# A change to a kernel

A Trainium2 kernel in raw Bass. Each change is traced through the code before it is run; then its result is given, and at the end why.

## The inputs

The reference program's inputs, by name, type and shape:

~~~text
x: float32 [2, 2048, 512]
ctx_1024: float32 [2, 77, 512]
L0_attn_Wq: float32 [512, 512]
L0_attn_Wk: float32 [512, 512]
L0_attn_Wv: float32 [512, 512]
L0_attn_Wo: float32 [512, 512]
L0_xattn_W_a: float32 [512, 512]
L0_xattn_W_p: float32 [100, 512]
L0_xattn_V_p: float32 [1, 100]
L0_ffn_rhs: float32 [512, 512]
~~~

## The kernel

This version passes the check below. Parts that the changes do not touch are left out, as marked.

~~~python
from contextlib import ExitStack
import concourse.bass as bass
from concourse import mybir
P = 128
ALU = mybir.AluOpType
ACT = mybir.ActivationFunctionType
F32 = mybir.dt.float32
F32R = mybir.dt.float32r
BF16 = mybir.dt.bfloat16
AX_X = mybir.AxisListType.X
AX_XY = mybir.AxisListType.XY
HEADS = 16
WINDOW = 2
INT8_MAX = 127.0
ROUND = 1.5 * 2.0 ** 23
OUTSIDE = -1.0e30
def decoder_kernel(nc, x, ctx_nat, ctx_T, wq, wk, wv, wo, wa_T, wp_T, v_p, rhs_T, rope, positions,
                   head_mask, identity, out):
    B, S, D = x.shape
    PH = wp_T.shape[2]
    CW = ctx_nat.shape[1]
    CP = ctx_T.shape[3]
    SQ = ctx_nat.shape[1] - 2 * WINDOW
    T = S // P
    NT = B * T
    DC = D // P
    HD = D // HEADS
    HP = HD // 2
    GR = D // HP
    HG = HEADS // DC
    GW = PH + CP
    x_t = x.rearrange("b (j p) d -> (b j) p d", p=P)
    out_t = out.rearrange("b (j p) d -> (b j) p d", p=P)
    with ExitStack() as ctx:
        def sb(name, shape, dt):
            return ctx.enter_context(nc.sbuf_tensor(name, shape, dt))
        def psum(name):
            return ctx.enter_context(nc.psum_tensor(name, [P, 512], F32))
        def sem(name):
            return ctx.enter_context(nc.semaphore(name))
        q_x = sb("q_x", [P, NT, D], F32)
        wqh = sb("wqh", [P, DC, D], F32R)
        wql = sb("wql", [P, DC, D], F32R)
        wkh = sb("wkh", [P, DC, D], F32R)
        wkl = sb("wkl", [P, DC, D], F32R)
        mh, ml = (wkh, wqh), (wkl, wql)
        wv_s = sb("wv_s", [P, DC, D], F32)
        wo_s = sb("wo_s", [P, DC, D], F32)
        gw = sb("gw", [P, B, DC, GW], F32)
        cv = sb("cv", [CW, B, D], F32)
        rq = sb("rq", [P, DC, D], BF16)
        rsb = sb("rsb", [P, D], F32)
        ksb = sb("ksb", [P, B, D], F32)
        rope_s = sb("rope_s", [P, 2, T, HP], F32)
        pos_s = sb("pos_s", [P, 3, CW], F32)
        vp_s = sb("vp_s", [P, PH], F32)
        mask_s = sb("mask_s", [P, P], F32)
        id_s = sb("id_s", [P, P], F32)
        id_b = sb("id_b", [P, P], BF16)
        ones = sb("ones", [P, P], F32)
        consts = sb("consts", [P, 4], F32)
        xin = sb("xin", [P, 2, D], F32)
        yo = sb("yo", [P, 2, D], F32)
        ysb = sb("ysb", [P, DC, D], F32)
        kvt = sb("kvt", [P, B, DC, P], F32)
        rdg = kvt[:, 1]
        cT_s = sb("cT_s", [P, B, DC, CP], F32)
        wp_s = sb("wp_s", [P, DC, PH], F32)
        bn1 = sb("bn1", [P, 6], F32)
        bn2 = sb("bn2", [P, 6], F32)
        bn3 = sb("bn3", [P, 6], F32)
        st = sb("st", [P, 3, 2, 6], F32)
        sm_ = sb("sm_", [P, 2, 16], F32)
        den = sb("den", [P, 4, GR], F32)
        R = sb("R", [P, 6, 2, D], F32R)
        xTh, xTl = R[:, 0], R[:, 1]
        xh, xl = R[:, 2], R[:, 3]
        kh, kl = R[:, 4], R[:, 5]
        qTh, qTl = R[:, 0], R[:, 1]
        F = sb("F", [P, 9, D], F32)
        xn = F[:, 0:2]
        kT1, kT2, qT1, qT2 = F[:, 2], F[:, 3], F[:, 4], F[:, 5]
        kr, qr, acc = F[:, 6], F[:, 7], F[:, 8]
        prod, qn, cn, cT, small = F[:, 0], F[:, 1:3], F[:, 3:5], F[:, 5:7], F[:, 7:9]
        c3, u3, y8, y9 = (wv_s[:, n, :] for n in range(4))
        aT = wo_s[:, 2, 0:2 * P].rearrange("p (s n) -> p s n", s=2)
        nq, nT = (wo_s[:, n, :].bitcast(BF16).rearrange("p (s n) -> p s n", s=2) for n in range(2))
        msk = small[:, :, 104:104 + CW]
        mk2 = small[:, :, 188:188 + CW]
        sco = small[:, :, 272:272 + CW]
        esc = small[:, :, 356:356 + CW]
        att = sb("att", [P, 2, CW], F32)
        gau = sb("gau", [P, 2, CW], F32)
        junk = sb("junk", [P, PH], F32)
        wk_s, wq_s, wa_s, rhs_s = (q_x[:, T + n * DC:T + (n + 1) * DC, :] for n in range(4))
        r_max, r_scale, r_inv = sm_[:, 0, 0:DC], sm_[:, 0, DC:2 * DC], sm_[:, 0, 2 * DC:3 * DC]
        rhs_i = wq_s[:, 2:4, :].bitcast(BF16).rearrange("p a (b n) -> p (a b) n", b=2)
        b = [psum(f"bank{i}") for i in range(8)]
        psT, psK, psQ, psX = b[0], b[1], b[2], b[3]
        psY = b[4:8]
        psQT, psO, psCT, psS, psAT, psW, psN, psF = b
        hid = psS[:, 0:PH]
        expd = psAT[:, P:P + CW]
        w_in = {n: sem(f"in_{n}") for n in
                (*(f"{w}{c}" for w in ("wq", "wk") for c in range(DC)), "wv", "wo", "wa", "wp", "vp", "rhs", "rope", "pos", "mask", "id", "cT", "cn")}
        xa_in = [sem("xa_in0"), sem("xa_in1")]
        xb_in = [sem("xb_in0"), sem("xb_in1")]
        stored = [sem("stored0"), sem("stored1")]
        names = """const_set wq_hi wq_lo wk_hi wk_lo idb_set
            bn1_done stats1 eps1 rstd1 norm1_set normed1
            T_done xTh_set xTl_set K_done Q_done Y_done
            xh_set xl_set kmul qmul kadd1 kadd qadd1 qadd kh_set kl_set ksum_set q_set acc_zero
            ksum_mm ksb_set y_out_a y_out_d kvt_mm kvt_set M_mm mh_set ml_set
            G_mm g_out wp_out
            r_amax r_sc r_scl r_inv r_u r_q rT_mm rq_set rdiag rsb_mm rsb_set
            prod_set den_g den_e den_set qn_set
            P1_done qTh_set qTl_set P2_done x1_set
            bn2_done stats2 eps2 rstd2 norm2_set normed2
            P3_done cT_set P4_done hid_set z_set tz_set p_set n1_set n_set s_set mx_set
            e_set sq_set g_set rs_set a_set P5_done aT_set P6_done x2_set
            bn3_done stats3 eps3 rstd3 norm3_set normed3
            amax_set sc_set inv_set u_set nq_set P7_done nT_set P8_done y8_set y9_set out_set""".split()
        s = {n: sem(n) for n in names}
        def some(count):
            return not isinstance(count, int) or count > 0
        def at(buf, i):
            return buf[:, i, :] if isinstance(i, int) else buf[:, bass.ds(i, 1), :].squeeze(1)
        def heads(ap):
            return ap.rearrange("p (g i) -> p g i", i=HP)
        def halves(ap):
            return ap.rearrange("p (c h n) -> p c h n", c=DC, h=2)
        def over_heads(ap):
            return ap.unsqueeze(1).broadcast_to([P, GR, HP])
        def keys(ps):
            return ps[:, 0:2 * B * CP].rearrange("p (m b n) -> p m b n", m=2, b=B)
        def chunk_pair(ps):
            return ps[:, :].bitcast(BF16).rearrange("p (c n) -> p c n", c=2)
        def f32(ap):
            return ap.bitcast(F32)
        def run(eng, a_step, middle, b_step, tiles, seam=None):
            def peeled(lo, hi, step):
                for i in range(lo, hi):
                    step(max(i, 0) // T, i, i % 2)
            def looped(lo, hi, step, bb):
                peeled(lo, hi, step)
            peeled(-A_AHEAD, A_FIRST, a_step)
            looped(A_FIRST, T - A_AHEAD, a_step, 0)
            peeled(T - A_AHEAD, T + A_SEAM, a_step)
            looped(T + A_SEAM, NT - A_AHEAD, a_step, 1)
            peeled(NT - A_AHEAD, NT + 1, a_step)
            middle()
            first, last = tiles[0], tiles[1]
            lo, hi = last + 2 + last % 2, (NT + first) // 2 * 2
            peeled(first, lo, b_step)
            if seam is None:
                looped(lo, hi, b_step, 0)
            else:
                mid = (T + seam[0]) // 2 * 2, (T + seam[1] + 1) // 2 * 2
                looped(lo, mid[0], b_step, 0)
                peeled(mid[0], mid[1], b_step)
                looped(mid[1], hi, b_step, 1)
            peeled(hi, NT + last + 1, b_step)
        def has(i, lag):
            return not isinstance(i, int) or 0 <= i - lag < NT
        def batch(bb, t):
            return t // T if isinstance(t, int) else bb
        A_AHEAD, A_FIRST, A_SEAM = 2, 2, 4
        def loaded(eng, sems, t, slot):
            eng.wait_ge(sems[slot], 8 * (t - slot) + 16)
        block = ctx.enter_context(nc.Block())
        @block.sync
        def _(sp):
            def load(dst, src, name):
                sp.dma_start(dst, src).then_inc(w_in[name], 16)
            def chunked(w):
                return w.rearrange("(c p) n -> p c n", p=P)
            def load_x(t, slot, buf, sems):
                src = x_t[t] if isinstance(t, int) else x_t[bass.ds(t, 1)].squeeze(0)
                sp.dma_start(buf[:, slot, :], src).then_inc(sems[slot], 16)
            load_x(0, 0, xin, xa_in)
            load(id_s[:, :], identity, "id")
            for c in range(DC):
                load(wk_s[:, c, :], wk[c * P:(c + 1) * P, :], f"wk{c}")
            load_x(1, 1, xin, xa_in)
            for c in range(DC):
                load(wq_s[:, c, :], wq[c * P:(c + 1) * P, :], f"wq{c}")
            load(rope_s[:, :, :, :], rope, "rope")
            def a_step(bb, i, slot):
                if has(i, -2) and has(i, 0):
                    sp.wait_ge(s["normed1"], i + 1)
                    load_x(i + 2, slot, xin, xa_in)
                if isinstance(i, int) and i == 1:
                    load(rhs_s, chunked(rhs_T), "rhs")
                    load(wa_s, chunked(wa_T), "wa")
                    load(cT_s[:, :, :, :], ctx_T.rearrange("b c p n -> p b c n"), "cT")
                    load(wp_s[:, :, :], wp_T.rearrange("c p n -> p c n"), "wp")
                if isinstance(i, int) and i == T - 2:
                    load(wv_s[:, :, :], chunked(wv), "wv")
                    load(mask_s[:, :], head_mask, "mask")
                    load(wo_s[:, :, :], chunked(wo), "wo")
                    load(cv[:, :, :], ctx_nat.rearrange("b n d -> n b d"), "cn")
                    load(pos_s[:, :, :], positions, "pos")
                    load(vp_s[:, :], v_p.broadcast_to([P, PH]), "vp")
            def middle():
                for t in range(2):
                    sp.wait_ge(s["normed1"], NT - 1 + t)
                    load_x(t, t, xin, xb_in)
            def b_step(bb, i, slot):
                if has(i, 1) and has(i, -1):
                    sp.wait_ge(s["x1_set"], i)
                    load_x(i + 1, 1 - slot, xin, xb_in)
                if has(i, 7):
                    store(i - 7, 1 - slot)
            def store(i, slot):
                sp.wait_ge(s["out_set"], i + 1)
                dst = out_t[i] if isinstance(i, int) else out_t[bass.ds(i, 1)].squeeze(0)
                sp.dma_start(dst, yo[:, slot, :]).then_inc(stored[slot], 16)
            run(sp, a_step, middle, b_step, (-1, 7))
            for n in range(2):
                sp.wait_ge(stored[n], 16 * (NT // 2))
        @block.gpsimd
        def _(pool):
# ... lines 223 to 227 left out
            def norm_scale(n, t, slot, reader, read):
                v = st[:, n - 1, slot]
                pool.wait_ge(s[f"stats{n}"], t + 1)
                if some(read):
                    pool.wait_ge(s[reader], read)
                pool.tensor_tensor(v[:, 2:3], v[:, 1:2], consts[:, 0:1], ALU.add).then_inc(s[f"eps{n}"], 1)
                pool.wait_ge(s[f"eps{n}"], t + 1)
                pool.tensor_tensor(v[:, 3:4], v[:, 2:3], consts[:, 1:2], ALU.pow).then_inc(s[f"rstd{n}"], 1)
            def rope_add(t, t1, t2, r, mul, add1, add, used, used_by):
                pool.wait_ge(s[mul], t + 1)
                if some(used_by):
                    pool.wait_ge(s[used], used_by)
                pool.tensor_tensor(halves(r)[:, :, 0, :], halves(t1)[:, :, 0, :], halves(t2)[:, :, 1, :],
                                   ALU.subtract).then_inc(s[add1], 1)
                pool.tensor_tensor(halves(r)[:, :, 1, :], halves(t2)[:, :, 0, :], halves(t1)[:, :, 1, :],
                                   ALU.add).then_inc(s[add], 1)
            def a_step(bb, i, slot):
                if has(i, -2):
                    norm_scale(1, i + 2, slot, "normed1", i + 1)
                if has(i, 0):
                    pool.wait_ge(s["xh_set"], i + 1)
                    if some(i - 1):
                        pool.wait_ge(s["Y_done"], i - 1)
                    pool.tensor_tensor(xl[:, slot, :], xn[:, slot, :], f32(xh[:, slot, :]), ALU.subtract)\
                        .then_inc(s["xl_set"], 1)
                    rope_add(i, kT1, kT2, kr, "kmul", "kadd1", "kadd", "ksum_set", i)
                    rope_add(i, qT1, qT2, qr, "qmul", "qadd1", "qadd", "q_set", i)
            def b_step(bb, i, slot):
                if isinstance(i, int) and i == -1:
                    pool.wait_ge(s["q_set"], NT)
                    pool.wait_ge(s["ksb_set"], 1)
                if isinstance(i, int) and i == T - 1:
                    pool.wait_ge(s["ksb_set"], 2)
                if has(i, -1):
                    if some(i + 1):
                        pool.wait_ge(s["den_g"], i + 1)
                    pool.tensor_tensor(prod, at(q_x, i + 1), ksb[:, batch(bb, i + 1), :], ALU.mult)\
                        .then_inc(s["prod_set"], 1)
                if has(i, 3):
                    norm_scale(2, i - 3, 1 - slot, "normed2", i - 4)
                if has(i, 0):
                    if some(i - 1):
                        pool.wait_ge(s["P1_done"], i - 1)
                    pool.wait_ge(s["den_set"], i + 1)
                if has(i, 7):
                    norm_scale(3, i - 7, 1 - slot, "normed3", i - 8)
                if has(i, 9):
                    pool.wait_ge(s["y8_set"], i - 8)
                    if some(i - 9):
                        pool.wait_ge(s["out_set"], i - 9)
                    pool.tensor_tensor(y9, y8, rsb[:, :], ALU.mult).then_inc(s["y9_set"], 1)
                if has(i, 0):
                    pool.tensor_tensor(heads(qn[:, slot, :]), heads(at(q_x, i)),
                                       den[:, 3, :].unsqueeze(2).broadcast_to([P, GR, HP]), ALU.mult)\
                        .then_inc(s["qn_set"], 1)
                if has(i, 9):
                    pool.wait_ge(s["y9_set"], i - 8)
                    if not isinstance(i, int) or i - 9 >= 2:
                        pool.wait_ge(stored[1 - slot], 8 * (i - 9 - (1 - slot)))
                    pool.tensor_tensor(yo[:, 1 - slot, :], at(q_x, i - 9), y9, ALU.add)\
                        .then_inc(s["out_set"], 1)
            run(pool, a_step, lambda: None, b_step, (-1, 9), (-1, -1))
        @block.scalar
        def _(act):
            def split_hi(dst, src, name):
                act.activation(dst, src, ACT.Copy).then_inc(s[name], 1)
            def norm(n, t, slot, dst, src):
                v = st[:, n - 1, slot]
                act.wait_ge(s[f"norm{n}_set"], t + 1)
                act.activation(dst, src, ACT.Identity, bias=v[:, 5:6], scale=v[:, 3:4])\
                    .then_inc(s[f"normed{n}"], 1)
            def a_step(bb, i, slot):
                now = i if isinstance(i, int) else None
                if now == T + 1:
                    y_out(1)
                if now == T + 2:
                    rT_out(0)
                if now == -1:
                    first_splits("wq", wqh, wq_s, 0, 2)
                if has(i, -1) and now != -1:
                    xT_hi(i + 1, 1 - slot)
                if now == T:
                    ksum_out(0, psX)
                if now == T + 1:
                    act.wait_ge(s["rsb_mm"], 1)
                    act.activation(rsb[:, :], psX[:, :], ACT.Copy).then_inc(s["rsb_set"], 1)
                if now == T + 2:
                    rT_out(1)
                if has(i, 0):
                    act.wait_ge(s["kadd"], i + 1)
                    if some(i - 1):
                        act.wait_ge(s["Y_done"], i - 1)
                    act.activation(kh[:, slot, :], kr, ACT.Relu).then_inc(s["kh_set"], 1)
                if has(i, -2):
                    if some(i + 1):
                        act.wait_ge(s["T_done"], i + 1)
# ... lines 324 to 335 left out
            def first_splits(name, hi, src, start, stop):
                for c in range(start, stop):
                    act.wait_ge(w_in[f"{name}{c}"], 16)
                    split_hi(hi[:, c, :], src[:, c, :], f"{name}_hi")
            def xT_hi(t, slot):
                act.wait_ge(s["T_done"], t + 1)
                if some(t - 1):
                    act.wait_ge(s["Q_done"], t - 1)
                split_hi(xTh[:, slot, :], psT[:, :], "xTh_set")
            def y_out(n):
                act.wait_ge(s["Y_done"], n * T)
                if n == 2:
                    act.wait_ge(s["kvt_mm"], 1)
                for c in range(0, 2):
                    act.activation(ysb[:, c, :], psY[c][:, :], ACT.Copy).then_inc(s["y_out_a"], 1)
            def m_hi(n, c, ps):
                act.wait_ge(s["M_mm"], DC * n + c + 1)
                split_hi(mh[n][:, c, :], ps[:, :], "mh_set")
            def preparation(i):
                if i == T - 2:
                    act.wait_ge(w_in["wp"], 16)
                    for n in range(B):
                        act.activation(gw[:, n, :, 0:PH], wp_s[:, :, :], ACT.Copy).then_inc(s["wp_out"], 1)
                if i in (T - 2, T - 1):
                    n = i - (T - 2)
                    act.wait_ge(s["G_mm"], n + 1)
                    act.activation(gw[:, :, 2 * n:2 * n + 2, PH:GW].rearrange("p b c n -> p c b n"),
                                   keys(psX), ACT.Copy).then_inc(s["g_out"], 1)
                if i == T - 1:
                    act.wait_ge(s["r_inv"], 1)
                    for c in range(DC):
                        act.activation(rhs_s[:, c, :], rhs_s[:, c, :], ACT.Copy,
                                       scale=r_inv[:, c:c + 1], bias=ROUND).then_inc(s["r_u"], 1)
                if i == T:
                    for c in range(DC):
                        act.wait_ge(s["r_u"], c + 1)
                        act.activation(rhs_i[:, c, :], rhs_s[:, c, :], ACT.Copy, bias=-ROUND)\
                            .then_inc(s["r_q"], 1)
            def ksum_out(n, ps):
                act.wait_ge(s["ksum_mm"], n + 1)
                act.activation(ksb[:, n, :], ps[:, :], ACT.Copy).then_inc(s["ksb_set"], 1)
            def rT_out(n):
                act.wait_ge(s["rT_mm"], n + 1)
                act.activation(rq[:, 2 * n:2 * n + 2, :], chunk_pair(psX), ACT.Copy).then_inc(s["rq_set"], 1)
            def middle():
                m_hi(0, 0, psX)
                m_hi(0, 1, psT)
                m_hi(0, 2, psK)
                y_out(2)
                m_hi(0, 3, psQ)
            def b_step(bb, i, slot):
# ... lines 387 to 391 left out
                if has(i, 4):
                    act.wait_ge(s["sq_set"], i - 3)
                    act.activation(gau[:, slot, :], esc[:, slot, :], ACT.Exp, scale=-0.5)\
                        .then_inc(s["g_set"], 1)
                if has(i, 7):
                    act.wait_ge(s["u_set"], i - 6)
                    if some(i - 8):
                        act.wait_ge(s["P7_done"], i - 8)
                    act.activation(nq[:, 1 - slot, :], u3, ACT.Copy, bias=-ROUND).then_inc(s["nq_set"], 1)
                if has(i, 4):
                    act.wait_ge(s["g_set"], i - 3)
# ... lines 403 to 407 left out
                if has(i, 2):
                    if some(i - 3):
                        act.wait_ge(s["P3_done"], i - 3)
                    norm(2, i - 2, slot, cn[:, slot, :], at(q_x, i - 2))
                if has(i, 3):
                    act.wait_ge(s["P4_done"], i - 2)
                    if some(i - 4):
                        act.wait_ge(s["z_set"], i - 4)
                    act.activation(hid, psS[:, 0:PH], ACT.Tanh).then_inc(s["hid_set"], 1)
                if has(i, 7):
                    act.wait_ge(s["P7_done"], i - 6)
                    act.activation(nT[:, 1 - slot, :], psN[:, 0:D // 2].bitcast(BF16), ACT.Copy)\
                        .then_inc(s["nT_set"], 1)
                if has(i, 6):
                    if some(i - 6):
                        act.wait_ge(s["u_set"], i - 6)
                    norm(3, i - 6, slot, c3, at(q_x, i - 6))
                if has(i, 3):
                    act.wait_ge(s["z_set"], i - 2)
                    act.activation(sm_[:, 1 - slot, 1:2], sm_[:, 1 - slot, 0:1], ACT.Tanh, scale=0.5).then_inc(s["tz_set"], 1)
                if has(i, 4):
                    act.wait_ge(s["P5_done"], i - 3)
                    act.activation(aT[0:CW, slot, :], psAT[0:CW, 0:P], ACT.Copy).then_inc(s["aT_set"], 1)
                if has(i, 3):
                    act.wait_ge(s["tz_set"], i - 2)
                    act.activation(sm_[:, 1 - slot, 2:3], sm_[:, 1 - slot, 1:2], ACT.Copy, scale=SQ / 2.0, bias=SQ / 2.0)\
                        .then_inc(s["p_set"], 1)
                if has(i, 2):
                    act.wait_ge(s["P3_done"], i - 1)
                    act.activation(cT[:, slot, :], psCT[:, :], ACT.Copy).then_inc(s["cT_set"], 1)
                if has(i, 3):
                    act.wait_ge(s["p_set"], i - 2)
                    if some(i - 4):
                        act.wait_ge(s["a_set"], i - 4)
                    act.activation(esc[:, 1 - slot, :], pos_s[:, 2, :], ACT.Square, bias=sm_[:, 1 - slot, 2:3], scale=-1.0)\
                        .then_inc(s["sq_set"], 1)
                if has(i, 7):
                    act.wait_ge(s["P8_done"], i - 6)
                    if some(i - 7):
                        act.wait_ge(s["y9_set"], i - 7)
                    act.activation(y8, psF[:, :], ACT.Copy, scale=st[:, 2, 1 - slot, 2:3])\
                        .then_inc(s["y8_set"], 1)
                if has(i, 6):
                    act.wait_ge(s["inv_set"], i - 5)
                    if some(i - 6):
                        act.wait_ge(s["nq_set"], i - 6)
                    act.activation(u3, c3, ACT.Copy, scale=st[:, 2, slot, 1:2], bias=ROUND)\
                        .then_inc(s["u_set"], 1)
                if isinstance(i, int) and i == 1:
                    ksum_out(1, psQ)
                    for c in range(DC):
                        m_hi(1, c, psY[c])
            run(act, a_step, middle, b_step, (0, 7))
        @block.vector
        def _(dve):
            def split_lo(dst, src, hi, name):
                dve.tensor_tensor(dst, src, f32(hi), ALU.subtract).then_inc(s[name], 1)
            dve.wait_ge(w_in["id"], 16)
            dve.tensor_copy(id_b[:, :], id_s[:, :]).then_inc(s["idb_set"], 1)
            def bn(n, t, src):
                dve.bn_stats([bn1, bn2, bn3][n - 1][:, :], src).then_inc(s[f"bn{n}_done"], 1)
            def norm_bias(n, t, slot):
                v = st[:, n - 1, slot]
                dve.wait_ge(s[f"rstd{n}"], t + 1)
                dve.tensor_scalar(v[:, 5:6], v[:, 0:1], v[:, 3:4], -1.0, ALU.mult, ALU.mult)\
                    .then_inc(s[f"norm{n}_set"], 1)
            def aggregate(n, t, slot):
                dve.bn_aggr(st[:, n - 1, slot, 0:2], [bn1, bn2, bn3][n - 1][:, :])\
                    .then_inc(s[f"stats{n}"], 1)
            def rope_mul(t, bb, ps, t1, t2, done, add, mul):
                dve.wait_ge(s[done], t + 1)
                if some(t):
                    dve.wait_ge(s[add], t)
                dve.tensor_tensor(heads(t1), heads(ps[:, :]), over_heads(at(rope_s[:, 0], t - batch(bb, t) * T)), ALU.mult)
                dve.tensor_tensor(heads(t2), heads(ps[:, :]), over_heads(at(rope_s[:, 1], t - batch(bb, t) * T)), ALU.mult)\
                    .then_inc(s[mul], 1)
            def xT_lo(t, slot):
                dve.wait_ge(s["xTh_set"], t + 1)
                if some(t - 1):
                    dve.wait_ge(s["Q_done"], t - 1)
                split_lo(xTl[:, slot, :], psT[:, :], xTh[:, slot, :], "xTl_set")
            def first_splits(name, hi, lo, src, start, stop):
                for c in range(start, stop):
                    dve.wait_ge(s[f"{name}_hi"], c + 1)
                    split_lo(lo[:, c, :], src[:, c, :], hi[:, c, :], f"{name}_lo")
            def rhs_scales():
# ... lines 494 to 496 left out
                dve.wait_ge(s["r_amax"], 1)
                dve.tensor_scalar(r_scale, r_max, 1e-12, 1.0 / INT8_MAX, ALU.max, ALU.mult)\
                    .then_inc(s["r_sc"], 1)
                dve.wait_ge(s["r_sc"], 1)
                dve.reciprocal(r_inv, r_scale).then_inc(s["r_inv"], 1)
                dve.wait_ge(s["r_inv"], 1)
                for c in range(DC):
                    dve.tensor_scalar(rdg[:, c, :], id_s[:, :], r_scale[:, c:c + 1], None, ALU.mult)\
                        .then_inc(s["rdiag"], 1)
            def a_step(bb, i, slot):
                now = i if isinstance(i, int) else None
                if has(i, -2):
# ... lines 509 to 541 left out
                if has(i, 0):
# ... lines 543 to 550 left out
                    dve.wait_ge(s["acc_zero"], batch(bb, i) + 1)
                    dve.scalar_tensor_tensor(acc, kr, 0.0, acc, ALU.max, ALU.add)\
                        .then_inc(s["ksum_set"], 1)
                if has(i, -2) and now not in (-2, -1):
                    norm_bias(1, i + 2, slot)
                if has(i, 0):
                    dve.wait_ge(s["qadd"], i + 1)
                    dve.tensor_scalar(at(q_x, i), qr, 0.0, None, ALU.max).then_inc(s["q_set"], 1)
                if now == T - 2:
                    rhs_scales()
                if now == T + 3:
                    dve.wait_ge(s["G_mm"], B)
                    dve.wait_ge(s["rT_mm"], 2)
                    dve.wait_ge(w_in["mask"], 16)
                    kv_mask(0)
            def y_out(n):
                dve.wait_ge(s["Y_done"], n * T)
                if n == 2:
                    dve.wait_ge(s["kvt_mm"], 1)
                for c in range(2, DC):
                    dve.tensor_copy(ysb[:, c, :], psY[c][:, :]).then_inc(s["y_out_d"], 1)
            def kv_mask(n):
                dve.wait_ge(s["kvt_mm"], n + 1)
                dve.tensor_tensor(kvt[:, n], psX[:, :].rearrange("p (c n) -> p c n", c=DC),
                                  mask_s[:, :].unsqueeze(1).broadcast_to([P, DC, P]), ALU.mult)\
                    .then_inc(s["kvt_set"], 1)
            def m_lo(n, c, ps):
                dve.wait_ge(s["mh_set"], DC * n + c + 1)
                split_lo(ml[n][:, c, :], ps[:, :], mh[n][:, c, :], "ml_set")
            def middle():
                m_lo(0, 0, psX)
                m_lo(0, 1, psT)
                b_step(0, -1, 1)
                b_step(0, 0, 0)
                m_lo(0, 2, psK)
                y_out(2)
                m_lo(0, 3, psQ)
                dve.wait_ge(w_in["vp"], 16)
                dve.wait_ge(w_in["pos"], 16)
            def b_step(bb, i, slot):
                den_h = den[:, 0, 0:HEADS].rearrange("p (c n) -> p c n", c=DC)
                if has(i, 7):
                    dve.wait_ge(s["bn3_done"], i - 6)
                    if some(i - 8):
                        dve.wait_ge(s["y8_set"], i - 8)
                if has(i, 0):
                    dve.wait_ge(s["den_e"], i + 1)
                    if some(i):
                        dve.wait_ge(s["qn_set"], i)
                    dve.reciprocal(den[:, 3, :], den[:, 2, :]).then_inc(s["den_set"], 1)
                if has(i, 7):
                    aggregate(3, i - 7, 1 - slot)
                if has(i, 3):
                    norm_bias(2, i - 3, 1 - slot)
                if has(i, 1):
                    dve.wait_ge(s["qTh_set"], i)
                    if some(i - 2):
                        dve.wait_ge(s["P2_done"], i - 2)
                    split_lo(qTl[:, 1 - slot, :], psQT[:, :], qTh[:, 1 - slot, :], "qTl_set")
                if has(i, 5):
                    dve.wait_ge(s["e_set"], i - 4)
                    dve.reciprocal(sm_[:, 1 - slot, 6:7], sm_[:, 1 - slot, 5:6]).then_inc(s["rs_set"], 1)
                if has(i, -1):
                    dve.wait_ge(s["prod_set"], i + 2)
                    dve.tensor_reduce(den_h, prod.rearrange("p (c h n i) -> p c n h i", c=DC, h=2, n=HG),
                                      AX_XY, ALU.add).then_inc(s["den_g"], 1)
                if has(i, 5):
                    dve.wait_ge(s["rs_set"], i - 4)
                    if some(i - 6):
                        dve.wait_ge(s["P5_done"], i - 6)
                    dve.scalar_tensor_tensor(att[:, 1 - slot, :], expd, sm_[:, 1 - slot, 6:7], gau[:, 1 - slot, :],
                                             ALU.mult, ALU.mult).then_inc(s["a_set"], 1)
                if has(i, 2):
                    loaded(dve, xb_in, i - 2, slot)
                    dve.wait_ge(s["P2_done"], i - 1)
                    dve.tensor_tensor(at(q_x, i - 2), xin[:, slot, :], psO[:, :], ALU.add)\
                        .then_inc(s["x1_set"], 1)
                if has(i, 2):
                    dve.wait_ge(s["x1_set"], i - 1)
                    if some(i - 2):
                        dve.wait_ge(s["stats2"], i - 2)
                if has(i, 7):
                    norm_bias(3, i - 7, 1 - slot)
                if has(i, 4):
                    dve.wait_ge(s["hid_set"], i - 3)
                    dve.tensor_tensor_reduce(out=junk[:, :], in0=hid, in1=vp_s[:, :],
                                             scale=1.0, scalar=0.0, op0=ALU.mult, op1=ALU.add,
                                             accum_out=sm_[:, slot, 0:1]).then_inc(s["z_set"], 1)
                if has(i, 2):
                    bn(2, i - 2, at(q_x, i - 2))
                if has(i, 6):
                    dve.wait_ge(s["P6_done"], i - 5)
                    dve.tensor_tensor(at(q_x, i - 6), at(q_x, i - 6), psW[:, :], ALU.add)\
                        .then_inc(s["x2_set"], 1)
                if has(i, 7):
                    dve.wait_ge(s["normed3"], i - 6)
                    dve.tensor_reduce(st[:, 2, 1 - slot, 0:1], c3, AX_X, ALU.max, apply_absolute_value=True)\
                        .then_inc(s["amax_set"], 1)
                if has(i, 2):
                    dve.wait_ge(s["bn2_done"], i - 1)
                    if some(i - 3):
                        dve.wait_ge(s["normed2"], i - 3)
                if has(i, 4):
                    dve.wait_ge(s["p_set"], i - 3)
                    dve.tensor_scalar(msk[:, slot, :], pos_s[:, 0, :], sm_[:, slot, 2:3], None, ALU.is_gt)\
                        .then_inc(s["n1_set"], 1)
                if has(i, 7):
                    dve.wait_ge(s["amax_set"], i - 6)
                    dve.tensor_scalar(st[:, 2, 1 - slot, 2:3], st[:, 2, 1 - slot, 0:1], 1e-12, 1.0 / INT8_MAX, ALU.max, ALU.mult)\
                        .then_inc(s["sc_set"], 1)
                if has(i, 2):
                    aggregate(2, i - 2, slot)
                if has(i, -1):
                    dve.wait_ge(s["den_g"], i + 2)
                    dve.tensor_scalar(den[:, 2, :].rearrange("p (c h n) -> p c h n", c=DC, h=2),
                                      den_h.unsqueeze(2).broadcast_to([P, DC, 2, HG]), 1e-6, None, ALU.add)\
                        .then_inc(s["den_e"], 1)
                if has(i, 7):
                    dve.wait_ge(s["sc_set"], i - 6)
                    dve.reciprocal(st[:, 2, 1 - slot, 1:2], st[:, 2, 1 - slot, 2:3]).then_inc(s["inv_set"], 1)
                if has(i, 4):
                    dve.wait_ge(s["n1_set"], i - 3)
                    dve.scalar_tensor_tensor(mk2[:, slot, :], pos_s[:, 1, :], sm_[:, slot, 2:3], msk[:, slot, :],
                                             ALU.is_le, ALU.add).then_inc(s["n_set"], 1)
                if has(i, 6):
                    dve.wait_ge(s["x2_set"], i - 5)
                    if some(i - 6):
                        dve.wait_ge(s["stats3"], i - 6)
                if has(i, 4):
                    dve.wait_ge(s["n_set"], i - 3)
                    dve.scalar_tensor_tensor(sco[:, slot, :], mk2[:, slot, :], OUTSIDE, psS[:, PH:PH + CW],
                                             ALU.mult, ALU.add).then_inc(s["s_set"], 1)
                if has(i, 6):
                    bn(3, i - 6, at(q_x, i - 6))
                if has(i, 4):
                    dve.wait_ge(s["s_set"], i - 3)
                    dve.tensor_reduce(sm_[:, slot, 4:5], sco[:, slot, :], AX_X, ALU.max, negate=True)\
                        .then_inc(s["mx_set"], 1)
            def b_step_after_first(bb, i, slot):
                if isinstance(i, int) and i == 2:
                    kv_mask(1)
                if isinstance(i, int) and i == 3:
                    for c in range(DC):
                        m_lo(1, c, psY[c])
                if not isinstance(i, int) or i > 0:
                    b_step(bb, i, slot)
            run(dve, a_step, middle, b_step_after_first, (-1, 7))
        @block.tensor
        def _(pe):
            def product(ps, stat_h, stat_l, mov_h, mov_l, n, arrives=None, opens=True, closes=True):
                last = None
                for c in range(n):
                    if arrives:
                        pe.wait_ge(s[arrives], c + 1)
                    for k, (a, m) in enumerate(((stat_h, mov_h), (stat_h, mov_l), (stat_l, mov_h))):
                        last = pe.matmul(ps, a(c), m(c), start=opens and c == 0 and k == 0,
                                         stop=closes and c == n - 1 and k == 2)
                return last
            def chunk(buf, slot):
                return lambda c: buf[:, slot, c * P:(c + 1) * P]
            def rows(buf):
                return lambda c: buf[:, c, :]
            def a_step(bb, i, slot):
                now = i if isinstance(i, int) else None
                if now == -1:
                    pe.wait_ge(w_in["id"], 16)
                if has(i, 0):
                    pe.wait_ge(s["xTl_set"], i + 1)
                    if some(i):
                        pe.wait_ge(s["kmul"], i)
                    product(psK[:, :], chunk(xTh, slot), chunk(xTl, slot), rows(wkh), rows(wkl), DC,
                            "wk_lo" if now == 0 else None).then_inc(s["K_done"], 1)
                if now in (T - 2, T - 1):
                    context_keys(now - (T - 2))
                if now == T:
                    pe.wait_ge(s["g_out"], B)
                    k_sum(0, psX)
                if now == T + 1:
                    rhs_scales()
                if now == T + 2:
                    rhs_transposes(1)
                if now == T + 3:
                    pe.wait_ge(s["rq_set"], 2)
# ... lines 734 to 762 left out
            def y_sum(i, slot, opens, closes):
                pe.wait_ge(s["kl_set"], i)
                pe.wait_ge(s["xl_set"], i)
                o = 1 - slot
                for c in range(DC):
                    last = product(psY[c][:, :], lambda _: xh[:, o, c * P:(c + 1) * P],
                                   lambda _: xl[:, o, c * P:(c + 1) * P],
                                   lambda _: kh[:, o, :], lambda _: kl[:, o, :], 1, None, opens, closes)
                last.then_inc(s["Y_done"], 1)
            def context_keys(q):
                if q == 0:
                    pe.wait_ge(w_in["wa"], 16)
                    pe.wait_ge(w_in["cT"], 16)
                if some(q):
                    pe.wait_ge(s["g_out"], q)
                for m in range(2):
                    for c in range(DC):
                        last = pe.matmul(keys(psX)[:, m], wa_s[:, c, (2 * q + m) * P:(2 * q + m + 1) * P],
                                         cT_s[:, :, c, :], start=c == 0, stop=c == DC - 1)
                last.then_inc(s["G_mm"], 1)
            def rhs_scales():
                pe.wait_ge(s["rdiag"], DC)
                pe.wait_ge(s["const_set"], 4)
                pe.wait_ge(s["ksb_set"], 1)
                for c in range(DC):
                    last = pe.matmul(psX[:, c * P:(c + 1) * P], ones[:, :], rdg[:, c, :],
                                     start=True, stop=True)
                last.then_inc(s["rsb_mm"], 1)
            def rhs_transposes(n):
                pe.wait_ge(s["idb_set"], 1)
                pe.wait_ge(s["r_q"], DC)
                pe.wait_ge(s["rsb_set"], 1)
                if some(n):
                    pe.wait_ge(s["rq_set"], n)
                for c in range(2):
                    for m in range(DC):
                        last = pe.transpose(chunk_pair(psX)[:, c, m * P:(m + 1) * P],
                                            rhs_i[:, m, (2 * n + c) * P:(2 * n + c + 1) * P], id_b[:, :])
                last.then_inc(s["rT_mm"], 1)
            def k_sum(n, ps):
                pe.wait_ge(s["ksum_set"], (n + 1) * T)
                pe.matmul(ps[:, :], ones[:, :], acc, start=True, stop=True).then_inc(s["ksum_mm"], 1)
            def kv_product(n):
                pe.wait_ge(w_in["wv"], 16)
                pe.wait_ge(s["y_out_a"], 2 * (n + 1))
                pe.wait_ge(s["y_out_d"], 2 * (n + 1))
                for c in range(DC):
                    for f in range(DC):
                        last = pe.matmul(psX[:, c * P:(c + 1) * P], wv_s[:, f, c * P:(c + 1) * P],
                                         ysb[:, f, c * P:(c + 1) * P], start=f == 0, stop=f == DC - 1)
                last.then_inc(s["kvt_mm"], 1)
            def m_product(n, c, ps):
                pe.matmul(ps[:, :], kvt[:, n, c, :], wo_s[:, c, :], start=True, stop=True)\
                    .then_inc(s["M_mm"], 1)
            def middle():
                pe.wait_ge(s["qmul"], NT)
                m_product(0, 3, psQ)
                pe.wait_ge(w_in["cn"], 16)
            def b_step(bb, i, slot):
# ... lines 822 to 859 left out
                if has(i, 7):
                    pe.wait_ge(s["nq_set"], i - 6)
                    if some(i - 7):
                        pe.wait_ge(s["nT_set"], i - 7)
                    for c in range(DC):
                        last = pe.transpose(psN[:, c * P // 2:(c + 1) * P // 2].bitcast(BF16),
                                            nq[:, 1 - slot, c * P:(c + 1) * P], id_b[:, :])
                    last.then_inc(s["P7_done"], 1)
                if now == 5:
                    pe.wait_ge(s["ml_set"], B * DC)
                if has(i, 5):
                    pe.wait_ge(s["aT_set"], i - 4)
                    if some(i - 5):
                        pe.wait_ge(s["x2_set"], i - 5)
                    pe.matmul(psW[:, :], aT[0:CW, 1 - slot, :], cv[:, batch(bb, i - 5), :], start=True, stop=True)\
                        .then_inc(s["P6_done"], 1)
                if now == 4:
                    pe.wait_ge(s["ml_set"], B * DC)
                if has(i, 4):
                    pe.wait_ge(s["a_set"], i - 3)
                    if some(i - 4):
                        pe.wait_ge(s["aT_set"], i - 4)
                    pe.transpose(psAT[0:CW, 0:P], att[:, slot, :], id_s[:, :]).then_inc(s["P5_done"], 1)
                if now == 2:
                    pe.wait_ge(s["ksb_set"], B)
                if has(i, 2):
                    pe.wait_ge(s["normed2"], i - 1)
                    if some(i - 2):
                        pe.wait_ge(s["cT_set"], i - 2)
                    for c in range(DC):
                        last = pe.transpose(psCT[:, c * P:(c + 1) * P], cn[:, slot, c * P:(c + 1) * P],
                                            id_s[:, :])
                    last.then_inc(s["P3_done"], 1)
                if now == 7:
                    pe.wait_ge(s["ml_set"], B * DC)
                if has(i, 7):
                    pe.wait_ge(s["nT_set"], i - 6)
                    if some(i - 7):
                        pe.wait_ge(s["y8_set"], i - 7)
                    for c in range(DC):
                        last = pe.matmul(psF[:, :], nT[:, 1 - slot, c * P:(c + 1) * P], rq[:, c, :],
                                         start=c == 0, stop=c == DC - 1)
                    last.then_inc(s["P8_done"], 1)
            run(pe, a_step, middle, b_step, (0, 7), (1, 5))
def kernel(x, ctx_1024, L0_attn_Wq, L0_attn_Wk, L0_attn_Wv, L0_attn_Wo, L0_xattn_W_a, L0_xattn_W_p,
           L0_xattn_V_p, L0_ffn_rhs):
    import numpy as np
    import concourse.bacc as bacc
    from concourse import mybir as mb
    from concourse.bass_utils import run_bass_kernel_spmd
    B, S, D = x.shape
    SQ = ctx_1024.shape[1]
    HD = D // HEADS
    T, HG = S // P, HEADS * P // D
    pairs = np.arange(D).reshape(D // P, HG, HD // 2, 2).transpose(0, 3, 1, 2).reshape(-1)
    spots = np.arange(-WINDOW, SQ + WINDOW)
    ext = np.clip(spots, 0, SQ - 1)
    even = np.concatenate([ext, ext[-1:]]) if len(ext) % 2 else ext
    freqs = (np.float32(1.0) / np.float32(10000.0) ** (np.arange(0, HD, 2, dtype=np.float32) / np.float32(HD)))
    ang = np.arange(S, dtype=np.float32)[:, None] * freqs.astype(np.float32)[None, :]
    rope = np.stack([np.cos(ang), np.sin(ang)]).reshape(2, T, P, HD // 2).transpose(2, 0, 1, 3)
    positions = np.broadcast_to(np.stack([spots - 1, spots + 2 * WINDOW - 1, ext]).astype(np.float32),
                                (P, 3, len(ext)))
    same_head = (np.arange(P)[:, None] // HD == np.arange(P)[None, :] % (P // 2) // (HD // 2))
    ctx = np.asarray(ctx_1024)
    arrays = {
        "x": np.asarray(x),
        "ctx_nat": ctx[:, ext, :],
        "ctx_T": ctx[:, even, :].transpose(0, 2, 1).reshape(B, D // P, P, len(even)),
        "wq": np.asarray(L0_attn_Wq)[:, pairs],
        "wk": np.asarray(L0_attn_Wk)[:, pairs],
        "wv": np.asarray(L0_attn_Wv),
        "wo": np.asarray(L0_attn_Wo),
        "wa_T": np.asarray(L0_xattn_W_a).T,
        "wp_T": np.asarray(L0_xattn_W_p).T.reshape(D // P, P, -1),
# ... lines 935 to 943 left out
    args = [nc.dram_tensor(n, a.shape, mb.dt.from_np(a.dtype), kind="ExternalInput").ap()
            for n, a in arrays.items()]
    args.append(nc.dram_tensor("out_0", (B, S, D), mb.dt.float32, kind="ExternalOutput").ap())
# ... lines 947 to 950 left out
~~~

## The check

Each version is built for the chip and then run in the instruction-level simulator with its race detector on. The run must end, and the outputs must be finite and agree with the reference within bounds. A version can fail by a data race, a semaphore race, a deadlock, NaN or inf, wrong values, a read of memory that it has not written, or a refusal by the build. The simulator fills memory that was never written with NaN and refuses most reads of bytes that still belong to an earlier tile.

## Change 1, to the kernel above

~~~diff
--- before.py
+++ after.py
@@ -82,7 +82,8 @@
         kT1, kT2, qT1, qT2 = F[:, 2], F[:, 3], F[:, 4], F[:, 5]
         kr, qr, acc = F[:, 6], F[:, 7], F[:, 8]
         prod, qn, cn, cT, small = F[:, 0], F[:, 1:3], F[:, 3:5], F[:, 5:7], F[:, 7:9]
-        c3, u3, y8, y9 = (wv_s[:, n, :] for n in range(4))
+        c3, u3 = wv_s[:, 0, :], wv_s[:, 1, :]
+        y9 = wv_s[:, 2:4, :]
         aT = wo_s[:, 2, 0:2 * P].rearrange("p (s n) -> p s n", s=2)
         nq, nT = (wo_s[:, n, :].bitcast(BF16).rearrange("p (s n) -> p s n", s=2) for n in range(2))
         msk = small[:, :, 104:104 + CW]
@@ -119,7 +120,7 @@
             P3_done cT_set P4_done hid_set z_set tz_set p_set n1_set n_set s_set mx_set
             e_set sq_set g_set rs_set a_set P5_done aT_set P6_done x2_set
             bn3_done stats3 eps3 rstd3 norm3_set normed3
-            amax_set sc_set inv_set u_set nq_set P7_done nT_set P8_done y8_set y9_set out_set""".split()
+            amax_set sc_set inv_set u_set nq_set P7_done nT_set P8_done y9_set out_set""".split()
         s = {n: sem(n) for n in names}
         def some(count):
             return not isinstance(count, int) or count > 0
@@ -271,11 +272,6 @@
                     pool.wait_ge(s["den_set"], i + 1)
                 if has(i, 7):
                     norm_scale(3, i - 7, 1 - slot, "normed3", i - 8)
-                if has(i, 9):
-                    pool.wait_ge(s["y8_set"], i - 8)
-                    if some(i - 9):
-                        pool.wait_ge(s["out_set"], i - 9)
-                    pool.tensor_tensor(y9, y8, rsb[:, :], ALU.mult).then_inc(s["y9_set"], 1)
                 if has(i, 0):
                     pool.tensor_tensor(heads(qn[:, slot, :]), heads(at(q_x, i)),
                                        den[:, 3, :].unsqueeze(2).broadcast_to([P, GR, HP]), ALU.mult)\
@@ -284,7 +280,7 @@
                     pool.wait_ge(s["y9_set"], i - 8)
                     if not isinstance(i, int) or i - 9 >= 2:
                         pool.wait_ge(stored[1 - slot], 8 * (i - 9 - (1 - slot)))
-                    pool.tensor_tensor(yo[:, 1 - slot, :], at(q_x, i - 9), y9, ALU.add)\
+                    pool.tensor_tensor(yo[:, 1 - slot, :], at(q_x, i - 9), y9[:, 1 - slot, :], ALU.add)\
                         .then_inc(s["out_set"], 1)
             run(pool, a_step, lambda: None, b_step, (-1, 9), (-1, -1))
         @block.scalar
@@ -441,12 +437,6 @@
                         act.wait_ge(s["a_set"], i - 4)
                     act.activation(esc[:, 1 - slot, :], pos_s[:, 2, :], ACT.Square, bias=sm_[:, 1 - slot, 2:3], scale=-1.0)\
                         .then_inc(s["sq_set"], 1)
-                if has(i, 7):
-                    act.wait_ge(s["P8_done"], i - 6)
-                    if some(i - 7):
-                        act.wait_ge(s["y9_set"], i - 7)
-                    act.activation(y8, psF[:, :], ACT.Copy, scale=st[:, 2, 1 - slot, 2:3])\
-                        .then_inc(s["y8_set"], 1)
                 if has(i, 6):
                     act.wait_ge(s["inv_set"], i - 5)
                     if some(i - 6):
@@ -591,8 +581,6 @@
                 den_h = den[:, 0, 0:HEADS].rearrange("p (c n) -> p c n", c=DC)
                 if has(i, 7):
                     dve.wait_ge(s["bn3_done"], i - 6)
-                    if some(i - 8):
-                        dve.wait_ge(s["y8_set"], i - 8)
                 if has(i, 0):
                     dve.wait_ge(s["den_e"], i + 1)
                     if some(i):
@@ -650,6 +638,12 @@
                     dve.wait_ge(s["bn2_done"], i - 1)
                     if some(i - 3):
                         dve.wait_ge(s["normed2"], i - 3)
+                if has(i, 8):
+                    dve.wait_ge(s["P8_done"], i - 7)
+                    if some(i - 9):
+                        dve.wait_ge(s["out_set"], i - 9)
+                    dve.scalar_tensor_tensor(y9[:, slot, :], psF[:, :], st[:, 2, slot, 2:3], rsb[:, :],
+                                             ALU.mult, ALU.mult).then_inc(s["y9_set"], 1)
                 if has(i, 4):
                     dve.wait_ge(s["p_set"], i - 3)
                     dve.tensor_scalar(msk[:, slot, :], pos_s[:, 0, :], sm_[:, slot, 2:3], None, ALU.is_gt)\
@@ -694,7 +688,7 @@
                         m_lo(1, c, psY[c])
                 if not isinstance(i, int) or i > 0:
                     b_step(bb, i, slot)
-            run(dve, a_step, middle, b_step_after_first, (-1, 7))
+            run(dve, a_step, middle, b_step_after_first, (-1, 8))
         @block.tensor
         def _(pe):
             def product(ps, stat_h, stat_l, mov_h, mov_l, n, arrives=None, opens=True, closes=True):
@@ -895,7 +889,7 @@
                 if has(i, 7):
                     pe.wait_ge(s["nT_set"], i - 6)
                     if some(i - 7):
-                        pe.wait_ge(s["y8_set"], i - 7)
+                        pe.wait_ge(s["y9_set"], i - 7)
                     for c in range(DC):
                         last = pe.matmul(psF[:, :], nT[:, 1 - slot, c * P:(c + 1) * P], rq[:, c, :],
                                          start=c == 0, stop=c == DC - 1)
~~~

### Trace

1. Diff in order.
 - Views: `y8` disappears, and `y9` becomes two slots over `wv_s[:, 2:4, :]`. `c3` and `u3` keep slices 0 and 1.
 - Names: `y8_set` is removed.
 - Pool: the multiply by `rsb` goes, and the final add reads `y9[:, 1 - slot, :]`.
 - Scalar: the `y8` copy goes, with its waits on `P8_done` and `y9_set`.
 - Vector: the `y8_set` wait before `aggregate(3, ..)` goes. A `scalar_tensor_tensor` is added under `has(i, 8)`, reading `psF` (bank 7), `st[:, 2, slot, 2:3]` and `rsb`, writing `y9[:, slot, :]`, and waiting on `P8_done` and `out_set`. The lag in `run` goes from 7 to 8.
 - Tensor: P8 waits on `y9_set` at `i - 7` instead of `y8_set`.

2. Slots. For tile t the new instruction runs at Vector step t+8, so `slot` is t%2. The scale was written at step t+7 into `st[:, 2, 1 - slot, 2:3]`, and 1-(t+7)%2 = t%2. Pool reads at step t+9 with `1 - slot` = t%2. Tile 0: scale slot 0, y9 slot 0, read slot 0. Tile 5: steps 12, 13 and 14, all naming slot 1. The three agree.

3. Loop bounds. With (-1, 8), `lo = last + 2 + last % 2` is 10, as it was with 7 (7+2+1). The last peel ends before NT+9. The last tile, NT-1, needs step NT+7, which is covered. At step NT+8 `has(i, 8)` is false, and every other lag is smaller, so that step issues nothing. The skip of i <= 0 in `b_step_after_first` does not touch lag 8. P8, y9 and out each increment NT times.

4. Operand rules. in0 is PSUM float32, in1 is SBUF, the pointer scalar is SBUF [P,1], and the output is SBUF. The Trainium skill's PSUM page allows a VectorE instruction one tensor input from PSUM, which holds here. All SBUF operands start at partition 0, so the quadrant hang does not apply. Shapes are [P, 512] with D = 512, one bank. No storage is added.

5. Is the scale visible to the same engine? The skill's VectorE page warns that program order alone leaves a [P,1] scalar stale. At step t+7 `dve.wait_ge(s["sc_set"], i - 6)` waits for t+1, before the reciprocal. The new instruction follows that wait, so the write has completed.

6. Is `rsb` written before Vector reads it? Scalar writes it in A step T+1 and increments `rsb_set`. Formerly Pool reached it through `y8_set`. Vector now depends on later Scalar increments: `m_lo` waits `mh_set`, and the Scalar activations behind those come after the `rsb` copy on a FIFO engine. PE also waits `rsb_set` in `rhs_transposes`, on the way to `rq_set` and P8. The read is ordered.

7. Can y9 overwrite live weights? `wv_s` is read by `kv_product`, n = 0 and 1. Vector waits `kvt_mm` for 2 in `kv_mask(1)` at step 2, and y9 is first written at step 8. No reader of the weights is left.

8. PSUM bank 7. P8 for tile t at PE step t+7 waits `y9_set` >= t, i.e. tiles through t-1 have been read out. Vector's read waits `P8_done` >= t+1. For t=0 the earlier users of the bank are `m_hi`/`m_lo` on `psY[3]`, closed by `pe.wait_ge(s["ml_set"], B * DC)` at 7. Writer and reader alternate strictly.

9. y9 reuse. Tile t waits `out_set` >= t-1 (i-9), so tiles through t-2 have been added, which frees this slot. At i=9 the value is 0 and is skipped, correctly, since slot 1 is fresh. At i=10 it waits for 1: tile 0 is out. Pool waits `y9_set` >= t+1 before its add. That wait also orders Pool after the x2 write of `q_x` tile t, an earlier Vector instruction.

10. What did the removed `y8_set` wait protect? Before aggregate(3, t) it proved that Scalar was done with `st` of tile t-2, both column 1 (read by the `u3` activation) and column 2 (read by y8). Does anything protect column 1 now? Aggregate(3, t) is at step t+7, and y9 of tile t-2 is at step t+6, behind `P8_done` >= t-1. That chain runs P8(t-2), `nT_set`, `P7_done`, `nq_set`, `u_set`, so the `u3` read is over. First case: tile 2 at step 9, y9(0) at step 8. Closed.

11. Column 2 is also written by Pool as eps3 of tile t. Pool waits `stats3` >= t+1, incremented by aggregate at Vector step t+7, after the y9(t-2) read at t+6. The skill calls the Vector queue strict FIFO; the kernel's `rope_mul` likewise publishes two products with one increment. Vector's own rewrite in `sc_set` is later still. Scalar's reads of columns 3 and 5 remain under the `normed3` waits: Pool asks for `i - 8` before column 3, and `norm_bias(3)` follows `rstd3`.

12. Other orders carried by the removed waits. The nT slot is rewritten after `P7_done` >= t+1, and P8(t-2) precedes P7(t) on PE, where matmuls complete in order. `nq` waits `P7_done`, `u3` waits `nq_set`, `c3` waits `u_set`, and `gau`/`esc` go through `a_set`. None needed y8. On Pool, `qn` has `P1_done`, and yo has `stored`.

13. Deadlock? Take Vector step i=20, tile 12. It needs `P8_done` 13, at the end of PE step 19. That P8 needs `nT_set` 13 (Scalar step 19) and `y9_set` 12 (Vector step 19). Before it in PE step 19, P3 needs `normed2` 18, whose `norm2_set` 18 comes from `norm_bias(2, 17)` at step 20, above y9. P5 needs `a_set` 16, tile 15, issued at step 20 above y9. P6 needs `x2_set` 14, from step 19. Scalar's step 19 through nT needs nothing in the printed lines from Vector beyond that `norm_bias` and `z_set` 15, which comes from step 18. So the new wait can be met.

14. The other wait, `out_set` 11, needs Pool step 19. Vector step 20 has already waited `prod_set` 22, Pool step 20's first instruction, so it is met. Pool's `y9_set` 11 at step 19 comes from Vector step 18. Next, `p_set` 17 after y9 needs `z_set` 17, issued at step 20 above y9, plus `P5_done` 16, which precedes P8 in PE step 19. SP stores tile 11 at step 18 on `out_set` 12, Pool step 20, whose y9 is at Vector step 19; Vector step 20 needs the tile 18 load from SP step 17. No ring appears.

15. Left-out parts of a_step, b_step and kernel (Scalar 387-391 and 403-407, PE 822-859) cannot be checked here. The diff does not change them, and a leftover `y8_set` there is not assumed.

16. Arithmetic: (psF × scale) × rsb, same factors and order as before, then the add of `q_x`. Each semaphore has one incrementing engine, `y9_set` now Vector alone.

17. Weighing: no fault was found. The riskiest point is the dropped guard on `st` before `aggregate(3, ..)`, closed by `dve.wait_ge(s["P8_done"], i - 7)` one step earlier together with Vector's order. The forecast is that the version passes, with some doubt left for the unseen lines.

Verdict before the run: it passes the check (chance of passing: 88 in 100).

### Result

The version passed the check. It also gave the right result on a Trainium2 chip.

## Why change 1 passed

A near version deadlocked:

~~~text
DeadlockException: Deadlock detected!
simulate(): machine quiescent with 7 timeline(s) still parked — deadlock:
  Core 0: DVE waits for PE, PE waits for DVE.
  Core 0: DVE is stuck at I-4099 (TensorScalarPtr, kernel.py:588): P8_done (Sem229) is 0 and must be >= 1. PE I-7475 (Matmult, kernel.py:894) would add 1, but comes 11 instructions after I-7462, where PE is stuck; 31 more instructions would add to it.
  Core 0: PE is stuck at I-7462 (EventSemaphore, just before kernel.py:876): a_set (Sem211) is 3 and must be >= 4. DVE I-4115 (TensorScalarPtr, kernel.py:615) would add 1, but comes 10 instructions after I-4099, where DVE is stuck; 28 more instructions would add to it.
[cut]
~~~

From that version to this one:

~~~diff
--- before.py
+++ after.py
@@ -582,10 +582,4 @@
                 if has(i, 7):
                     dve.wait_ge(s["bn3_done"], i - 6)
-                if has(i, 8):
-                    dve.wait_ge(s["P8_done"], i - 7)
-                    if some(i - 9):
-                        dve.wait_ge(s["out_set"], i - 9)
-                    dve.scalar_tensor_tensor(y9[:, slot, :], psF[:, :], st[:, 2, slot, 2:3], rsb[:, :],
-                                             ALU.mult, ALU.mult).then_inc(s["y9_set"], 1)
                 if has(i, 0):
                     dve.wait_ge(s["den_e"], i + 1)
@@ -645,4 +639,10 @@
                     if some(i - 3):
                         dve.wait_ge(s["normed2"], i - 3)
+                if has(i, 8):
+                    dve.wait_ge(s["P8_done"], i - 7)
+                    if some(i - 9):
+                        dve.wait_ge(s["out_set"], i - 9)
+                    dve.scalar_tensor_tensor(y9[:, slot, :], psF[:, :], st[:, 2, slot, 2:3], rsb[:, :],
+                                             ALU.mult, ALU.mult).then_inc(s["y9_set"], 1)
                 if has(i, 4):
                     dve.wait_ge(s["p_set"], i - 3)
~~~

The riskiest place is where the new Vector instruction stands in its step, because it waits for the end of a Tensor step.

Take Vector step 8, tile 0. `dve.wait_ge(s["P8_done"], i - 7)` asks for 1, which PE adds at the end of its step 7. Earlier in that step, P5 waits `pe.wait_ge(s["a_set"], i - 3)`, which is 4, and P3 waits `normed2` at 6. Vector supplies both in its own step 8: `att` for tile 3 raises `a_set` to 4, and `norm_bias(2, i - 3, 1 - slot)` for tile 5 feeds `normed2`. In this version both stand above the `P8_done` wait, so PE can finish.

The near version had the block directly after the `bn3_done` wait, above both. Its message names the ring: DVE is stuck at I-4099 with `P8_done` 0 of 1, and PE is stuck at I-7462 with `a_set` 3 of 4. The increment is DVE I-4115, 10 instructions after I-4099. Moving the block down is the only difference.

The rule comes from the code and the message: a queue issues in order, so an increment placed behind a blocked wait never arrives. The dropped `y8_set` guard on `st` is covered by `P8_done` one Vector step earlier.

The trace in hindsight. The forecast was right. Step 13 decided it: it put `norm_bias` and `att` above y9 and matched them to P3 and P5, the latter being exactly the pair in the near version's message. It counted at i=20 (`a_set` 16, `normed2` 18, `P8_done` 13). The same count at i=8 gives 4, 6 and 1, as the message shows for `a_set` and `P8_done`.

Step 15 left the unprinted Scalar and Tensor lines open. The passing run settles them for deadlock and for a leftover `y8_set` wait. The chip run gave the right result too.

To carry over. When work moved to another engine waits for the last result of a peer's step, list every wait that the peer meets earlier in that step, and check that the increments this engine owes them stand above the new wait.
